# A change to a kernel

A Trainium2 kernel in raw Bass. Each change is traced through the code before it is run; then its result is given, and at the end why.

## The inputs

From the reference program:

~~~python
kernel_name = 'mk_prb_d1_jaxref_r8_52eec8'
~~~

The reference program's inputs, by name, type and shape:

~~~text
L0_attn_x: float32 [8, 1024, 128]
L0_attn_W_qkv: float32 [128, 384]
L0_attn_W_o: float32 [128, 128]
L0_ffn_centroids: float32 [8, 128]
L0_ffn_ln_g: float32 [8, 128]
L0_ffn_ln_b: float32 [8, 128]
L0_ffn_w1: float32 [8, 512, 128]
L0_ffn_b1: float32 [8, 512]
L0_ffn_w2: float32 [8, 128, 512]
L0_ffn_b2: float32 [8, 128]
~~~

## The kernel

This version passes the check below. Parts that the changes do not touch are left out, as marked.

~~~python
import concourse.bass as bass
from concourse import mybir
from contextlib import ExitStack
F32, BF16 = mybir.dt.float32, mybir.dt.bfloat16
I32, U32 = mybir.dt.int32, mybir.dt.uint32
ALU = mybir.AluOpType
ACT = mybir.ActivationFunctionType
AX = mybir.AxisListType.X
def reach(eng, sem, value):
    if value > 0:
        eng.wait_ge(sem, value)
def moe_attention_kernel(nc, x, w_qkv, w_o, centroids, ln_g, ln_b, w1, b1, w2, b2, out):
    B, L, D = x.shape
    E, F, _ = w1.shape
    P = 128
    H = 16
    DK = D // H
    NCH = L // P
    NT = B * NCH
    NTOK = B * L
    HALF = B // 2
    NQ = NT // HALF
# ... lines 23 to 38 left out
    assert RT >= NTOK // P + 1
# ... lines 40 to 42 left out
    STEPS = [(0, 0, B // 2), (0, B // 2, B)] + [(c, 0, B) for c in range(1, NCH)]
    RAW = 3
    x_v = x.rearrange("b (c p) d -> p c b d", p=P)
    slots_d = nc.dram_tensor("slots_d", ((E * RT + 1) * P, ROW), F32, kind="Internal").ap()
    out_v = out.rearrange("b (c p) d -> p c b d", p=P)
    slots_v = slots_d.rearrange("(k p) r -> p k r", p=P)
    out_rows = out.rearrange("b l d -> (b l) d")
    ctx = ExitStack()
    with ctx:
        def sb(name, shape, dt=F32):
            return ctx.enter_context(nc.sbuf_tensor(name, shape, dt))
        def sem(name):
            return ctx.enter_context(nc.semaphore(name))
        S = {}
        def s(name):
            if name not in S:
                S[name] = sem(name)
            return S[name]
        def bcast(v, axis, n):
# ... lines 62 to 70 stand in the diff
        wqkv = sb("wqkv", [P, 3 * D])
        wo = sb("wo", [P, D])
        ident = sb("ident", [P, P])
        causal = sb("causal", [P, CH])
        headmask = sb("headmask", [P, P])
        gmask = sb("gmask", [P, J * DK])
        eps = sb("eps", [P, 1])
        junk = sb("junk", [P, 1])
        small = sb("small", [E * FC + 3 * E, D])
        NSM = E * FC + 3 * E
        smallT = sb("smallT", [P, 2 * 32])
# ... lines 82 to 89 stand in the diff
        rstd = sb("rstd", [P, NT])
        nmr = sb("nmr", [P, NT])
        qx = sb("qx", [P, 2, HALF, J, P])
        qT = sb("qT", [P, 2, HALF * P])
        kT = sb("kT", [P, 2, HALF * P])
        kn = sb("kn", [P, 2, HALF * D])
        sq = sb("sq", [P, HALF * D])
        kvar = sb("kvar", [P, HALF * H])
        kstd = sb("kstd", [P, HALF * H])
        krs = sb("krs", [P, HALF * H])
        vp = sb("vp", [P, HALF * D])
        vz = sb("vz", [P, 2, NC, HALF, G, PAIRS, J * DK])
        TW = NC * PAIRS * CH
        pr = sb("pr", [P, 2, G, PAIR * TW])
        y = sb("y", [P, 2, HALF * P])
        SW = J * DK
        GW = 64
        state = sb("state", [P, B, GW])
# ... lines 108 to 114 stand in the diff
        aff = sb("aff", [P, NT, E])
        rt1 = sb("rt1", [P, BATCH, E])
        rank = sb("rank", [P, BATCH, E])
        scan = sb("scan", [P, 2, BATCH, E], BF16)
        total = sb("total", [P, NT, E], BF16)
        wide = sb("wide", [P, NS * E])
        eidf = wide[:, :].rearrange("p (k e) -> p k e", e=E)
        ohb = sb("ohb", [P, NT, E], BF16)
        ones_v = sb("ones_v", [P, P])
        notbefore = sb("notbefore", [P, P], BF16)
        onesb = sb("onesb", [P, P], BF16)
        desc = sb("desc", [P, E])
        iot_i = sb("iot_i", [P, NS], I32)
        iotk = sb("iotk", [P, NS])
        cnt = sb("cnt", [P, 2, E])
        cnt_i = sb("cnt_i", [P, E], I32)
        before = sb("before", [P, E, E])
# ... lines 132 to 144 left out
        xs = rows[:, 0:DEEP, :]
# ... lines 146 to 148 left out
        assert NS * E >= 4 * D
# ... lines 150 to 153 left out
        BANK = 512
        sc = ctx.enter_context(nc.psum_tensor("sc", [P, G * BANK], F32))
        SC = [sc[:, g * BANK:(g + 1) * BANK] for g in range(G)]
        fab = ctx.enter_context(nc.psum_tensor("fab", [P, 2 * BANK], F32))
        FA, FB = fab[:, 0:BANK], fab[:, BANK:2 * BANK]
        banks = [FA, FB]
        Y = [ctx.enter_context(nc.psum_tensor(f"y_bank{i}", [P, BANK], F32)) for i in range(2)]
        XA, XB = SC[2], SC[3]
        RANK = HALF * GW
        def own_columns(up, par, c):
            v = vz[CH * up:CH * (up + 1), par, c, 0, 0, 0, 2 * DK * up:2 * DK * up + DK]
            return bass.AP(tensor=vz, offset=v.offset,
                           ap=[[2 * NC * HALF * G * PAIRS * SW, CH], [PAIRS * SW, HALF * G], [SW + DK, PAIRS], [1, DK]])
        def values_of(up, c):
            return vp[CH * c:CH * (c + 1), :].rearrange("p (q j d) -> p q j d", j=J, d=DK)[:, :, 2 * up:2 * up + 2, :]
        def by_act(h):
# ... lines 170 to 177 stand in the diff
        def load_experts(eng, regs, i):
            eng.load(regs, eid_i[0:1, RING * i:RING * i + RING + 4])
            return [eng.snap(r, min_val=0, max_val=E - 1) for r in regs]
# ... lines 181 to 205 stand in the diff
                sp.wait_ge(s("zero_ready"), 2)
                sp.dma_start(slots_d[E * RT * P:(E * RT + 1) * P, :], empty[:, :]).then_inc(s("tails"), 16)
                sp.wait_ge(s("tail_ready"), 1)
                regs = [sp.alloc_register(f"tail{e}") for e in range(E)]
                sp.load(regs, tail_i[0:1, 0:E])
                for e in range(E):
                    row = sp.snap(regs[e], min_val=0, max_val=((E - 1) * RT + RT - 1) * P)
                    sp.dma_start(slots_d[bass.ds(row, P), :], empty[:, :]).then_inc(s("tails"), 16)
            for st, (c, lo, hi) in enumerate(STEPS[:2]):
                sp.dma_start(xin[:, c, lo:hi, :], x_v[:, c, lo:hi, :]).then_inc(s(f"x_in{st}"), 16)
            sp.dma_start(wqkv[:, :], w_qkv).then_inc(s("wqkv_in"), 16)
            sp.dma_start(small[0:E * FC, :], b1.rearrange("e (c p) -> (e c) p", p=P)).then_inc(s("small_in"), 16)
            sp.dma_start(small[E * FC:E * FC + E, :], centroids).then_inc(s("small_in"), 16)
            sp.dma_start(small[E * FC + E:E * FC + 2 * E, :], ln_g).then_inc(s("small_in"), 16)
# ... lines 220 to 247 stand in the diff
            def load_slots(i):
                last = min(RING, NS - RING * i)
                sp.load(tiles[0:last], place_i[0:1, RING * i:RING * i + last])
                for j in range(last):
                    k = RING * i + j
                    a = k % DEEP
                    tile = sp.snap(tiles[j], min_val=0, max_val=E * RT)
                    reach(sp, s(f"out_done{a}"), 16 * (k // DEEP))
                    sp.dma_start(xs[:, a, :], slots_v[:, bass.ds(tile, 1), :]).then_inc(s(f"se_in{a}"), 16)
            sp.wait_ge(s("eid_ready"), 1)
            sp.wait_ge(s("tails"), 16 * (E + 1))
            for a in range(2):
                sp.wait_ge(s(f"scattered{a}"), 16 * NT // 2)
            load_slots(0)
            store_quad(NQ - 2)
# ... lines 263 to 265 left out
            for a in range(DEEP):
                sp.wait_ge(s(f"out_done{a}"), 16 * ((NS - a + DEEP - 1) // DEEP))
        @block.gpsimd
        def _(pool):
# ... lines 270 to 289 left out
            pool.iota(iot_i[:, :], [[1, NS]], base=0, channel_multiplier=0).then_inc(s("pool_m"), 1)
            pool.iota(id_i[:, :].rearrange("p (c b) -> p c b", b=B), [[P, NCH], [L, B]], base=0,
                      channel_multiplier=1).then_inc(s("pool_m"), 1)
            pool.iota(tail0_i[:, :], [[RT * P, E]], base=0, channel_multiplier=0).then_inc(s("pool_m"), 1)
            pool.wait_ge(s("zero_ready"), 1)
            pool.memset(empty[:, D + 2:D + 3].bitcast(I32), NTOK).then_inc(s("zero_ready"), 1)
            pool.wait_ge(s("pool_m"), 8)
            pool.wait_ge(s("lnx_dve"), 2)
            for c in range(NC):
                pool.memset(vz[:, 1, c, :, :, :, :], 0.0).then_inc(s("vz_zero1"), 1)
            pool.wait_ge(s("vz_zero1"), NC)
            sent = [0]
            def ln_norm(st, tiles):
                c = STEPS[st][0]
# ... lines 304 to 310 stand in the diff
                pool.wait_ge(s("v_sb"), n + 1)
                reach(pool, s("av_ps"), 2 * (n - 1))
                if n == 0:
                    pool.wait_ge(s("vz_zero0"), NC)
                reach(pool, s("pr_even"), min(2 * n, ROUTED))
                for a in range(2):
                    reach(pool, s(f"scattered{a}"), 16 * ((sent[0] + 1 - a) // 2))
                pool.tensor_copy(own_columns(0, n % 2, 0), values_of(0, 0))
                pool.tensor_copy(own_columns(1, n % 2, 1), values_of(1, 1)).then_inc(s("vz_own"), 1)
                pool.wait_ge(s("vz_own"), n + 1)
            def mask_scores(h):
                pool.wait_ge(s("se_sb"), h + 1)
                pv = pr[:, h % 2, 0, :].rearrange("p (j t) -> p j t", t=CH)
                pool.tensor_tensor(pv, pv, bcast(causal[:, :], 1, PAIR * TW // CH), ALU.mult).then_inc(s("pr_even"), 1)
            def send_rows(count):
                for t in range(sent[0], min(NT, sent[0] + count)):
                    if t % BATCH == 0:
                        pool.wait_ge(s("route_done"), t // BATCH + 1)
                        pool.wait_ge(s("rows_done"), t // BATCH + 1)
                    pool.indirect_dma_start(slots_d, bass.IndirectOffsetOnAxis(ap=pos_i[:, t:t + 1], axis=0),
                                            rows[:, t, :], None)\
                        .then_inc(s(f"scattered{t % 2}"), 16)
                    sent[0] = t + 1
            def state_middle(n):
                half = n % 2
# ... lines 336 to 339 left out
                else:
                    pool.tensor_tensor(smid[:, :, :], state[:, half * HALF:(half + 1) * HALF, :], dstate[:, 0, :, :],
                                       ALU.add).then_inc(s("smid_ready"), 1)
            def state_end(n):
                half = n % 2
                pool.wait_ge(s("smid_ready"), n + 1)
                reach(pool, s("intera_ps"), n - 1)
                pool.tensor_tensor(state[:, half * HALF:(half + 1) * HALF, :], smid[:, :, :], dstate[:, 1, :, :],
                                   ALU.add).then_inc(s("state_ready"), 1)
            values_own(0)
            for h in range(ROUTED):
# ... lines 351 to 358 left out
                if h % 2 == 0:
                    if n > 3:
                        send_rows(1)
                    if n + 1 < NCH:
                        ln_norm(n + 2, range(4))
                        ln_norm(n + 2, (4,))
                    else:
                        pool.wait_ge(s("q_ps"), n + 2)
                        send_rows(1)
                else:
                    if n + 1 >= NCH:
                        send_rows(1)
                    if n + 1 < LATE:
                        values_own(n + 1)
# ... lines 373 to 382 stand in the diff
            def scatter_out(k):
                a = k % DEEP
                pool.wait_ge(s("ye_ready"), k + 1)
                pool.indirect_dma_start(out_rows,
                                        bass.IndirectOffsetOnAxis(ap=xs[:, a, D + 2:D + 3].bitcast(U32), axis=0),
                                        ye[:, a, :], None, bounds_check=NTOK - 1, oob_is_err=False,
                                        compute_op=ALU.add).then_inc(s(f"out_done{a}"), 16)
            for k in range(NS):
                scatter_out(k)
        @block.scalar
        def _(act):
            def ln_root(st):
                c, lo, hi = STEPS[st]
                act.wait_ge(s("mv_ready"), st + 1)
                if c >= 2:
                    act.wait_ge(s("rstd_ready"), c)
                nc.scalar.activation(std[:, c % 2, lo:hi], mv[:, c * B + lo:c * B + hi, 1], ACT.Sqrt, bias=eps[:, 0:1])\
                    .then_inc(s("std_ready"), 1)
            def ln_norm(st, tiles):
                c = STEPS[st][0]
# ... lines 403 to 409 stand in the diff
                act.wait_ge(s("xT_ps"), u + 1)
                nc.scalar.activation(xT[:, HALF * u:HALF * (u + 1), :],
                                     bank[:, :].rearrange("p (i t) -> p i t", t=P), ACT.Copy).then_inc(s("xT_sb"), 1)
            def affT_copy(b):
                act.wait_ge(s("affT_ps"), b + 1)
                reach(act, s("aff_ps"), b)
                nc.scalar.activation(affT[:, :], Y[0][:, :], ACT.Copy).then_inc(s("affT_sb"), 1)
            def q_expand(n, j):
                if j == 0:
                    act.wait_ge(s("qT_sb") if n else s("q_ps"), n + 1)
                    reach(act, s("sc_ps"), 2 * (n - 1))
                q = qT[:, n % 2, :] if n else FA
                ins = nc.scalar.activation(qx[:, n % 2, :, j, :], q.rearrange("p (i t) -> p i t", t=P), ACT.Copy,
                                           scale=gmask[:, j * DK:j * DK + 1])
                if j == J - 1:
                    ins.then_inc(s("qx_sb"), 1)
            def q_copy(n):
                act.wait_ge(s("q_ps"), n + 1)
                reach(act, s("inter_ps"), n - 1)
                nc.scalar.activation(qT[:, n % 2, :], FA, ACT.Copy).then_inc(s("qT_sb"), 1)
# ... lines 430 to 433 left out
            def k_root(n):
                act.wait_ge(s("kvar_ready"), n + 1)
                reach(act, s("krs_ready"), n)
                nc.scalar.activation(kstd[:, :], kvar[:, :], ACT.Sqrt, scale=1.0 / DK, bias=eps[:, 0:1])\
                    .then_inc(s("kstd_ready"), 1)
            def second_root(b):
                act.wait_ge(s("var2_ready"), b + 1)
                tiles = slice(b * BATCH, (b + 1) * BATCH)
                nc.scalar.activation(tmp_nt2[:, tiles], tmp_nt[:, tiles], ACT.Sqrt, bias=eps[:, 0:1])\
                    .then_inc(s("std2_ready"), 1)
            def score_copy(h):
                act.wait_ge(s("sc_ps"), h + 1)
# ... lines 446 to 459 left out
            def small_copy():
                act.wait_ge(s("small_ps"), 1)
                nc.scalar.activation(smallT[:, 0:NSM], Y[1][:, 0:NSM], ACT.Copy).then_inc(s("small_sb"), 1)
            def kT_copy(n):
                act.wait_ge(s("kT_ps"), n + 1)
                reach(act, s("sc_ps"), 2 * (n - 1))
# ... lines 466 to 470 left out
            def y_copy(n):
                act.wait_ge(s("av_ps"), 2 * n + 2)
                reach(act, s("out_ps"), n - 1)
                nc.scalar.activation(y[:, n % 2, :], Y[n % 2][:, :], ACT.Copy).then_inc(s("y_sb"), 1)
            def w1_copy(e):
                act.wait_ge(s("w1_ps"), e + 1)
                nc.scalar.activation(wts[:, WE * e:WE * e + F], XA, ACT.Copy, scale=gT[:, e:e + 1])\
                    .then_inc(s("w1_sb"), 1)
            def w2_copy(e):
                act.wait_ge(s("w2_ps"), e + 1)
                act.wait_ge(s("v_ps"), 2 * e + 2)
                nc.scalar.activation(wts[:, WE * e + F:WE * (e + 1)], XB, ACT.Copy).then_inc(s("w2_sb"), 1)
# ... lines 483 to 491 left out
                q_expand(0, j)
            k_square(0)
            xT_copy(1, Y[0])
            k_root(0)
            score_copy(0)
            q_copy(0)
            values_across(0)
            kT_copy(1)
            for h in range(NH):
                n = h // 2
                more = n + 1 < NQ
                norm = n + 1 < NCH
                if h % 2 == 0:
                    if h and by_act(h):
# ... lines 506 to 517 stand in the diff
                else:
                    if more:
                        k_root(n + 1)
                        q_expand(n + 1, 1)
                    if by_act(h):
                        score_copy(h)
                    if norm:
                        ln_norm(n + 2, (5, 6))
                    if more:
                        q_expand(n + 1, 2)
                        q_expand(n + 1, 3)
                    if n < 8 and n % 2 == 1:
                        affT_copy(n // 2)
                    if n and n + 2 < NQ:
                        kT_copy(n + 2)
# ... lines 533 to 535 left out
                    elif n - 7 < E:
# ... lines 537 to 540 left out
                    if more:
                        values_across(n + 1)
                    if more and n + 1 >= LATE:
# ... lines 544 to 554 left out
            def se_relu(k, e):
                act.wait_ge(s("h_ps"), k + 1)
                reach(act, s("d_ps"), k - 1)
                for c in range(FC):
                    last = nc.scalar.activation(ht[:, k % 2, c * P:(c + 1) * P], inner(k)[:, c * P:(c + 1) * P],
                                                ACT.Relu, bias=b1T[:, bass.ds(e * FC + c, 1)])
# ... lines 561 to 590 left out
        def _(dve):
# ... lines 592 to 597 left out
            nc.vector.memset(onesb[:, :], 1.0)
            for e in range(E):
                nc.vector.memset(base[:, e:e + 1], float(e * RT))
            nc.vector.memset(eid_i[:, 0:2], 0)
            nc.vector.memset(eid_i[:, NS + 2:NS + RING], 0)
            for e in range(E):
                nc.vector.memset(desc[:, e:e + 1], float(E - e))
                nc.vector.memset(before[:, e, e:E], 0.0)
                if e:
                    nc.vector.memset(before[:, e, 0:e], 1.0)
            nc.vector.memset(smallT[:, NSM:2 * 32], 0.0).then_inc(s("small_sb"), 1)
            nc.vector.memset(rows[:, :, D + 3], 0.0)
            for c in range(NC):
                nc.vector.memset(vz[:, 0, c, :, :, :, :], 0.0).then_inc(s("vz_zero0"), 1)
            def ln_stats(st, tiles):
# ... lines 613 to 619 stand in the diff
                c, lo, hi = STEPS[st]
                dve.wait_ge(s("stats_done"), st + 1)
                for b in range(lo, hi):
                    last = nc.vector.bn_aggr(mv[:, c * B + b, :], stats[:, c % 2, b, :])
                last.then_inc(s("mv_ready"), 1)
            def ln_inverse(st):
                c, lo, hi = STEPS[st]
                dve.wait_ge(s("std_ready"), st + 1)
                nc.vector.reciprocal(rstd[:, c * B + lo:c * B + hi], std[:, c % 2, lo:hi]).then_inc(s("rstd_ready"), 1)
                dve.wait_ge(s("rstd_ready"), st + 1)
            def ln_shift(st):
                c, lo, hi = STEPS[st]
                nc.vector.scalar_tensor_tensor(out=nmr[:, c * B + lo:c * B + hi], in0=mv[:, c * B + lo:c * B + hi, 0],
                                               scalar=-1.0, in1=rstd[:, c * B + lo:c * B + hi], op0=ALU.mult,
                                               op1=ALU.mult).then_inc(s("nmr_ready"), 1)
            def ln_norm(st, tiles):
# ... lines 636 to 642 stand in the diff
            ln_moments(0)
            dve.wait_ge(s("pool_m"), 8)
            nc.vector.tensor_reduce(out=gmask[:, :], in_=headmask[:, :].rearrange("p (g k) -> p k g", g=G), axis=AX,
                                    op=ALU.add).then_inc(s("masks_ready"), 1)
            ln_inverse(0)
            ln_shift(0)
            ln_norm(0, (2, 3))
            ln_stats(1, range(*STEPS[1][1:]))
            ln_moments(1)
            dve.wait_ge(s("wqkv_in"), 16)
            wk = wqkv[:, D:2 * D].rearrange("p (h d) -> p h d", d=DK)
            link(nc.vector.tensor_reduce(out=tmp_nt[:, 0:H], in_=wk, axis=AX, op=ALU.add))
            link(nc.vector.tensor_scalar(tmp_nt[:, 0:H], tmp_nt[:, 0:H], 1.0 / DK, None, ALU.mult))
            nc.vector.tensor_tensor(wk, wk, bcast(tmp_nt[:, 0:H], 2, DK), ALU.subtract).then_inc(s("wqkv_ready"), 1)
            ln_inverse(1)
            ln_shift(1)
            ln_norm(1, (6, 7))
            nc.vector.tensor_reduce(out=smask[:, :], in_=headmask[:, :].rearrange("p (g k) -> p k g", k=GW), axis=AX,
                                    op=ALU.add)
            def kT_copy(n):
                dve.wait_ge(s("kT_ps"), n + 1)
                reach(dve, s("sc_ps"), 2 * (n - 1))
# ... lines 665 to 669 left out
            def k_var(n):
                dve.wait_ge(s("sq_ready"), n + 1)
                nc.vector.tensor_reduce(out=kvar[:, :], in_=sq[:, :].rearrange("p (h d) -> p h d", d=DK), axis=AX,
                                        op=ALU.add).then_inc(s("kvar_ready"), 1)
# ... lines 674 to 676 left out
            def v_scale(n, bank):
                dve.wait_ge(s("v_ps"), n + 1)
# ... lines 679 to 685 left out
            def score_mask(h):
                dve.wait_ge(s("sc_ps"), h + 1)
# ... lines 688 to 699 left out
                reach(dve, s("state_ready"), min(n, NQ - 2))
                chunks = NC if n < NQ - 2 else 1
                nc.vector.tensor_tensor(dstate[:, 0:chunks, :, :],
                                        fab[:, :].rearrange("p (c w) -> p c w", w=BANK)[:, 0:chunks, 0:HALF * GW]
                                        .rearrange("p c (i k) -> p c i k", k=GW),
                                        bcast(bcast(smask[:, :], 1, HALF), 1, chunks), ALU.mult).then_inc(s("dst_sb"), 1)
            def state_steps(n):
                st = state[:, (n % 2) * HALF:(n % 2 + 1) * HALF, :]
                dve.wait_ge(s("dst_sb"), n + 1)
                reach(dve, s("inter_ps"), n)
                nc.vector.tensor_tensor(smid[:, :, :], st, dstate[:, 0, :, :], ALU.add).then_inc(s("smid_ready"), 1)
                if n < NQ - 2:
                    dve.wait_ge(s("smid_ready"), n + 1)
                    reach(dve, s("intera_ps"), n - 1)
                    nc.vector.tensor_tensor(st, smid[:, :, :], dstate[:, 1, :, :], ALU.add).then_inc(s("state_ready"), 1)
# ... lines 715 to 723 stand in the diff
                for c in range(FC):
                    last = nc.vector.scalar_tensor_tensor(out=w1raw[:, e % RAW, c, :], in0=w1raw[:, e % RAW, c, :], scalar=1.0,
                                                          in1=lbb[:, e, :], op0=ALU.mult, op1=ALU.mult,
                                                          accum_out=fold[:, c:c + 1])
                link(last)
                nc.vector.tensor_tensor(b1T[:, e * FC:(e + 1) * FC], smallT[:, e * FC:(e + 1) * FC], fold[:, :],
                                        ALU.add).then_inc(s("b1_fold"), 1)
            def over_e(v):
                return bcast(v, 2, E)
            def over_t(v, n=NT):
                return bcast(v, 1, n)
            def aff_copy(b):
                dve.wait_ge(s("aff_ps"), b + 1)
                nc.vector.tensor_copy(aff[:, b * BATCH:(b + 1) * BATCH, :].rearrange("p (g i) e -> p i g e", g=G),
                                      Y[0][:, :].rearrange("p (i g r) -> p i g r", i=HALF, g=G)[:, :, :, 0:E])\
                    .then_inc(s("aff_sb"), 1)
            def choose(b):
                tiles = slice(b * BATCH, (b + 1) * BATCH)
                dve.wait_ge(s("aff_sb"), b + 1)
                link(nc.vector.tensor_reduce(out=rows[:, tiles, D + 1], in_=aff[:, tiles, :], axis=AX, op=ALU.max))
                link(nc.vector.tensor_tensor(rt1[:, :, :], aff[:, tiles, :], over_e(rows[:, tiles, D + 1]), ALU.is_ge))
# ... lines 745 to 747 left out
            def count(b):
# ... lines 749 to 751 left out
                while step < BATCH:
# ... lines 753 to 755 left out
                    ins = nc.vector.tensor_tensor(nxt[:, step:BATCH, :], cur[:, step:BATCH, :],
                                                  cur[:, 0:BATCH - step, :], ALU.add)
# ... lines 758 to 763 left out
                if b:
                    dve.wait_ge(s("counted"), b)
                    nc.vector.tensor_tensor(cur, cur, over_t(total[:, first - 1, :], BATCH), ALU.add)\
                        .then_inc(s("counted"), 1)
            def second_norm(b):
                tiles = slice(b * BATCH, (b + 1) * BATCH)
                link(nc.vector.tensor_tensor(tmp_nt[:, tiles], rstd[:, tiles], rstd[:, tiles], ALU.mult))
                nc.vector.tensor_tensor(tmp_nt[:, tiles], tmp_nt[:, tiles], mv[:, tiles, 1], ALU.mult)\
                    .then_inc(s("var2_ready"), 1)
            def second_rstd(b):
                tiles = slice(b * BATCH, (b + 1) * BATCH)
                dve.wait_ge(s("std2_ready"), b + 1)
                nc.vector.reciprocal(rows[:, tiles, D], tmp_nt2[:, tiles]).then_inc(s("rows_done"), 1)
            def ranks(b):
                dve.wait_ge(s("rank_ps"), b + 1)
                if b == NB - 1:
                    link(nc.vector.tensor_scalar(cnt_i[:, :], FA[:, RANK + BATCH * E:RANK + BATCH * E + E], float(P - 1), None, ALU.add))
                nc.vector.tensor_tensor(rank[:, :, :], FA[:, RANK:RANK + BATCH * E].rearrange("p (t e) -> p t e", e=E),
                                        ohb[:, b * BATCH:(b + 1) * BATCH, :], ALU.mult).then_inc(s("rank_sb"), 1)
            def places(b):
                tiles = slice(b * BATCH, (b + 1) * BATCH)
                dve.wait_ge(s("rank_sb"), b + 1)
                link(nc.vector.tensor_reduce(out=top[:, tiles], in_=rank[:, :, :], axis=AX, op=ALU.add))
                nc.vector.tensor_copy(pos_i[:, tiles], top[:, tiles]).then_inc(s("route_done"), 1)
            def tiles_of_experts():
                nc.vector.scalar_tensor_tensor(out=tail_i[:, :], in0=cnt_i[:, :], scalar=float(1 - P), in1=tail0_i[:, :],
                                               op0=ALU.add, op1=ALU.add).then_inc(s("tail_ready"), 1)
# ... lines 791 to 794 left out
                link(nc.vector.tensor_reduce(out=cnt[:, 1, :], in_=ahead[:, :, :], axis=AX, op=ALU.add))
                link(nc.vector.tensor_tensor(cnt[:, 1, :], cnt[:, 0, :], cnt[:, 1, :], ALU.add))
            def slots_begun():
                link(nc.vector.tensor_scalar(cnt[:, 0, :], cnt[:, 0, :], -1.0, float(RT), ALU.mult, ALU.add))
                link(nc.vector.tensor_tensor(eidf, over_t(cnt[:, 1, :], NS), bcast(iotk[:, :], 2, E), ALU.is_le))
            def experts_of_slots():
                link(nc.vector.tensor_reduce(out=place[:, 0:NS], in_=eidf, axis=AX, op=ALU.add))
# ... lines 802 to 804 left out
            def slots_placed():
                link(nc.vector.tensor_reduce(out=place[:, 0:NS], in_=eidf, axis=AX, op=ALU.add))
                link(nc.vector.tensor_tensor(place[:, 0:NS], place[:, 0:NS], iotk[:, :], ALU.add))
# ... lines 808 to 815 left out
            def se_weights(k, e):
                reach(dve, s("d_ps"), k - 2)
                nc.vector.tensor_copy(ws[:, k % 3, :], wts[:, bass.ds(e * WE, WE)]).then_inc(s("ws_ready"), 1)
            def se_shift(k, e):
# ... lines 820 to 822 left out
                nc.vector.scalar_tensor_tensor(out=yb[:, k % 2, :], in0=b2b[:, e, :], scalar=xs[:, a, D + 1:D + 2],
                                               in1=xs[:, a, 0:D], op0=ALU.mult, op1=ALU.add).then_inc(s("yb_ready"), 1)
            def se_result(k):
# ... lines 826 to 829 left out
                nc.vector.scalar_tensor_tensor(out=ye[:, a, :], in0=banks[k % 2][:, 0:D],
                                               scalar=xs[:, a, D + 1:D + 2], in1=yb[:, k % 2, :], op0=ALU.mult,
                                               op1=ALU.add).then_inc(s("ye_ready"), 1)
# ... lines 833 to 835 left out
            ln_stats(2, range(4, B))
# ... lines 837 to 839 left out
            v_scale(0, Y[1])
            nc.vector.tensor_scalar(notbefore[:, :], ones_v[:, :], 1.0, None, ALU.subtract)
            nc.vector.tensor_copy(iotk[:, :], iot_i[:, :])
            nc.vector.tensor_copy(rows[:, :, D + 2].bitcast(I32), id_i[:, :])
            for h in range(NH):
                n = h // 2
                more = n + 1 < NQ
                norm = n + 1 < NCH
                stat = n + 2 < NCH
                if h % 2 == 0:
# ... lines 850 to 864 left out
                    if stat:
                        ln_stats(n + 3, range(4))
                    if n in (2, 4, 6):
                        second_norm(n // 2 - 1)
                        choose(n // 2 - 1)
                    if n in (3, 5, 7, 9):
                        places(n // 2 - 1)
                    if n == LATE:
                        tiles_of_experts()
                    if n == LATE + 1:
                        slots_begun()
                    if n == LATE + 2:
                        experts_of_slots()
                    if n == LATE + 3:
# ... lines 879 to 885 stand in the diff
                else:
                    if more:
                        k_var(n + 1)
                    score_mask(h)
                    if more:
                        k_rstd(n + 1)
                        v_scale(n + 1, FB)
# ... lines 893 to 904 stand in the diff
                        e = load_experts(dve, regs, 0)
                    if n in (2, 4, 6, 8):
                        count(n // 2 - 1)
                        second_rstd(n // 2 - 1)
                    if stat:
                        ln_stats(n + 3, range(4, B))
                        ln_moments(n + 3)
                    if n < 8 and n % 2 == 1:
                        aff_copy(n // 2)
                    if n == 7:
                        second_norm(NB - 1)
                        choose(NB - 1)
            se_scale(2)
            result(NQ - 1)
            dve.wait_ge(s("sc_ps"), NH)
            dve.wait_ge(s("b2_in"), 16)
# ... lines 921 to 934 left out
        def _(pe):
# ... lines 936 to 941 left out
            def small_transpose():
                pe.wait_ge(s("small_in"), 64)
                nc.tensor.transpose(Y[1][:, 0:NSM], small[:, :], ident[0:NSM, 0:NSM]).then_inc(s("small_ps"), 1)
            def x_transpose(u, bank):
                pe.wait_ge(s("lnx_act") if u < 2 else s("lnx_pool"), u + 1 if u < 2 else u - 1)
                if u >= 2 and u % 2:
                    pe.wait_ge(s("lnx_act"), u // 2 + 2)
                if u < 2 or u % 2:
                    pe.wait_ge(s("lnx_dve"), u + 1 if u < 2 else u // 2 + 2)
                for i in range(HALF):
                    last = nc.tensor.transpose(bank[:, i * P:(i + 1) * P], rows[:, HALF * u + i, 0:D], ident[:, :])
                last.then_inc(s("xT_ps"), 1)
            def affinities(b):
                n = 2 * b + 1
                pe.wait_ge(s("res_ready"), n)
                pe.wait_ge(s("xT_sb"), HALF * (b + 1))
                pe.wait_ge(s("small_sb"), 2)
                for g in range(G):
                    u = G * b + g
                    last = mm(Y[0][32 * g:32 * (g + 1), :], cenT, xT[:, HALF * u:HALF * (u + 1), :]
                              .rearrange("p i t -> p (i t)"), start=True, stop=True)
                last.then_inc(s("affT_ps"), 1)
            def affinities_back(b):
                pe.wait_ge(s("affT_sb"), b + 1)
                for i in range(HALF):
                    last = nc.tensor.transpose(Y[0][:, i * P:(i + 1) * P], affT[:, i * P:(i + 1) * P], ident[:, :])
                last.then_inc(s("aff_ps"), 1)
            def turned(n):
                if n + 1 < NCH:
                    pe.wait_ge(s("xT_sb"), 2 * n + 4)
                elif n - 7 < E:
                    pe.wait_ge(s("w1_sb"), n - 6)
                    pe.wait_ge(s("w2_sb"), n - 6)
            def q_project(n):
                if n:
                    pe.wait_ge(s("dst_sb"), n)
                if n in (4, 6, 8, 10):
                    pe.wait_ge(s("rank_sb"), n // 2 - 1)
                mm(FA, wqkv[:, 0:D], xT[:, HALF * n:HALF * (n + 1), :].rearrange("p i t -> p (i t)"), start=True,
                   stop=True).then_inc(s("q_ps"), 1)
            def kT_project(n):
                if n == 1:
                    pe.wait_ge(s("kn_sb"), 1)
                elif n:
# ... lines 986 to 996 left out
            def v_project(n, bank):
# ... lines 998 to 1001 left out
                last.then_inc(s("v_ps"), 1)
            def w1_transpose(e):
                pe.wait_ge(s(f"w_in{e % RAW}"), 32 * (e // RAW + 1))
                for c in range(FC):
                    last = nc.tensor.transpose(XA[:, c * P:(c + 1) * P], w1raw[:, e % RAW, c, :], ident[:, :])
                last.then_inc(s("w1_ps"), 1)
            def w2_transpose(e):
                for c in range(FC):
                    last = nc.tensor.transpose(XB[:, c * P:(c + 1) * P], w2raw[:, e % RAW, c * P:(c + 1) * P], ident[:, :])
                last.then_inc(s("w2_ps"), 1)
# ... lines 1012 to 1023 left out
            def scores(h):
# ... lines 1025 to 1043 left out
                last.then_inc(s("sc_ps"), 1)
            def bank_y_free(n):
                reach(pe, s("res_ready"), n - 1)
                if n % 2 == 0 and 2 <= n <= 8:
                    pe.wait_ge(s("aff_sb"), n // 2)
            def inter_first(n):
                half = n % 2
                if n >= 2:
# ... lines 1052 to 1054 left out
                    for i in range(HALF):
                        for a in range(P // GW):
                            r = slice(GW * a, GW * (a + 1))
                            last = mm(Y[half][r, i * P:i * P + CH], state[r, half * HALF + i, :],
                                      qT[r, half, i * P:i * P + CH], start=(i == 0), stop=False)
                    last.then_inc(s("intera_ps"), 1)
            def inter_second(n):
                half = n % 2
                pe.wait_ge(s("smid_ready"), n + 1)
                pe.wait_ge(s("qT_sb"), n + 1)
                for i in range(HALF):
                    for a in range(P // GW):
                        r = slice(GW * a, GW * (a + 1))
                        last = mm(Y[half][r, i * P + CH:(i + 1) * P], smid[r, i, :], qT[r, half, i * P + CH:(i + 1) * P],
                                  start=False, stop=False)
                last.then_inc(s("inter_ps"), 1)
            def products(h):
                n = h // 2
                half = n % 2
# ... lines 1074 to 1080 left out
                for b in range(PAIR):
# ... lines 1082 to 1084 left out
                    for c in range(NC):
                        for p in range(PAIRS):
                            for g in range(G):
                                k = b * TW + (c * PAIRS + p) * CH
                                last = mm(Y[half][SW * g:SW * (g + 1), i * P + CH * c:i * P + CH * (c + 1)],
                                          vz[:, half, c, i, g, p, :], pr[:, h % 2, g, k:k + CH],
# ... lines 1091 to 1093 left out
            def output(n):
                pe.wait_ge(s("y_sb"), n + 1)
                for i in range(HALF):
                    last = mm(Y[n % 2][:, i * D:(i + 1) * D], y[:, n % 2, i * P:(i + 1) * P], wo[:, :], start=True, stop=True)
                last.then_inc(s("out_ps"), 1)
# ... lines 1099 to 1110 left out
            x_transpose(0, SC[0])
            keep_busy(9)
            pe.wait_ge(s("wqkv_in"), 16)
            pe.wait_ge(s("xT_sb"), 1)
            q_project(0)
            pe.wait_ge(s("wqkv_ready"), 1)
            kT_project(0)
            x_transpose(1, Y[0])
            k_transpose(0)
            v_project(0, Y[1])
            pe.wait_ge(s("wo_in"), 16)
            for n in range(NQ):
                more = n + 1 < NQ
                norm = n + 1 < NCH
                scores(2 * n)
# ... lines 1126 to 1140 stand in the diff
                if n < 8 and n % 2 == 1:
                    affinities(n // 2)
                if more:
# ... lines 1144 to 1151 stand in the diff
                    affinities_back(n // 2)
                if more:
                    pe.wait_ge(s("so_sb"), 2 * n + 2)
                    if norm:
                        x_transpose(2 * n + 2, XA)
                        x_transpose(2 * n + 3, XB)
                    else:
                        w1_transpose(n - 7)
                        w2_transpose(n - 7)
                if n == 0:
                    small_transpose()
                    kT_project(2)
                if more:
                    state_step(n + 1)
                    inter_second(n)
# ... lines 1167 to 1172 left out
            def se_up(k):
# ... lines 1174 to 1176 left out
                for c in range(FC):
                    last = mm(inner(k)[:, c * P:(c + 1) * P], ws[:, k % 3, c * P:(c + 1) * P], xsT[:, k % 2, :],
                              start=True, stop=True)
                last.then_inc(s("h_ps"), 1)
            def se_down(k):
                pe.wait_ge(s("ht_sb"), k + 1)
                reach(pe, s("ye_ready"), k - 1)
                for c in range(FC):
                    last = mm(banks[k % 2][:, 0:D], ht[:, k % 2, c * P:(c + 1) * P],
                              ws[:, k % 3, F + c * D:F + (c + 1) * D], start=(c == 0), stop=(c == FC - 1))
# ... lines 1187 to 1190 left out
            output(NQ - 1)
# ... lines 1192 to 1221 left out
~~~

## The check

Each version is built for the chip and then run in the instruction-level simulator with its race detector on. The run must end, and the outputs must be finite and agree with the reference within bounds. A version can fail by a data race, a semaphore race, a deadlock, NaN or inf, wrong values, a read of memory that it has not written, or a refusal by the build. The simulator fills memory that was never written with NaN and refuses most reads of bytes that still belong to an earlier tile.

## Change 1, to the kernel above

~~~diff
--- before.py
+++ after.py
@@ -62,9 +62,14 @@
             shape = list(v.shape)
             return v.unsqueeze(axis).to_broadcast(shape[:axis] + [n] + shape[axis:])
         WE = F + FC * D
-        tokens = sb("tokens", [P, 3 * WE])
-        xin = tokens[:, 0:2 * B * D].rearrange("p (a b d) -> p a b d", a=2, b=B)
-        ws = tokens[:, :].rearrange("p (a w) -> p a w", a=3)
+        CW = B * D
+        tokens = sb("tokens", [P, NCH * CW])
+        xin = tokens[:, :].rearrange("p (c b d) -> p c b d", c=NCH, b=B)
+        b2b = tokens[:, 0:E * D].rearrange("p (e d) -> p e d", d=D)
+        lbb = tokens[:, CW:CW + E * D].rearrange("p (e d) -> p e d", d=D)
+        ws = tokens[:, 2 * CW:2 * CW + 3 * WE].rearrange("p (a w) -> p a w", a=3)
+        WSC = 2 + (3 * WE + CW - 1) // CW
+        assert E * D <= CW and WSC <= NCH - 1
         rows = sb("rows", [P, NT, ROW])
         xT = sb("xT", [P, NT, P])
         wts = xT[:, :, :].rearrange("p t k -> p (t k)")
@@ -82,8 +87,6 @@
         b1T = sb("b1T", [P, E * FC])
         cenT = smallT[:, E * FC:E * FC + 32]
         gT = smallT[:, E * FC + E:E * FC + 2 * E]
-        b2b = sb("b2b", [P, E, D])
-        lbb = sb("lbb", [P, E, D])
         stats = sb("stats", [P, 2, B, 6])
         mv = sb("mv", [P, NT, 2])
         std = sb("std", [P, 2, B])
@@ -108,7 +111,6 @@
         smid = sb("smid", [P, HALF, GW])
         dstate = sb("dstate", [P, NC, HALF, GW])
         smask = sb("smask", [P, GW])
-        res = sb("res", [P, 2, HALF, D])
         w1raw = sb("w1raw", [P, RAW, FC, D])
         w2raw = sb("w2raw", [P, RAW, F])
         affT = sb("affT", [P, HALF * P])
@@ -170,8 +172,8 @@
             return 1 if h < ROUTED else 0
         def inner(k):
             return SC[2 + k % 2] if k else FA
-        def out_early(n):
-            return n % 2 == 1 and n < 9
+        def ranked(n):
+            return n in (3, 5, 7, 9)
         block = ctx.enter_context(nc.Block())
         def expert_registers(eng):
             return [eng.alloc_register(f"expert{j}") for j in range(RING + 4)]
@@ -181,25 +183,14 @@
         @block.sync
         def _(sp):
             def load_tokens(c):
-                if c == 2:
-                    sp.wait_ge(s("lnx_act"), 2)
-                if c > 2:
-                    sp.wait_ge(s("lnx_act"), c)
-                    sp.wait_ge(s("lnx_pool"), 2 * (c - 2))
-                if c >= 2:
-                    sp.wait_ge(s("lnx_dve"), c)
-                sp.dma_start(xin[:, c % 2, :, :], x_v[:, c, :, :]).then_inc(s(f"x_in{c + 1}"), 16)
-            def load_resid(n):
-                half = n % 2
-                reach(sp, s(f"attn_out{half}"), 16 * (n // 2))
-                sp.dma_start(res[:, half, :, :], x_v[:, n // 2, half * HALF:(half + 1) * HALF, :])\
-                  .then_inc(s(f"resid_in{half}"), 16)
-            def load_expert(e):
+                sp.dma_start(xin[:, c, :, :], x_v[:, c, :, :]).then_inc(s(f"x_in{c + 1}"), 16)
+            def load_w1(e):
                 reach(sp, s("w1_ps"), e - RAW + 1)
-                reach(sp, s("w2_ps"), e - RAW + 1)
                 reach(sp, s("b1_fold"), e - RAW + 1)
                 sp.dma_start(w1raw[:, e % RAW, :, :], w1.rearrange("e (c p) d -> p e c d", p=P)[:, e, :, :])\
                   .then_inc(s(f"w_in{e % RAW}"), 16)
+            def load_w2(e):
+                reach(sp, s("w2_ps"), e - RAW + 1)
                 sp.dma_start(w2raw[:, e % RAW, :], w2.rearrange("e d f -> d e f")[:, e, :])\
                   .then_inc(s(f"w_in{e % RAW}"), 16)
             def fill_tails():
@@ -220,28 +211,34 @@
             sp.dma_start(small[E * FC + 2 * E:NSM, :], ln_b).then_inc(s("small_in"), 16)
             load_tokens(1)
             sp.dma_start(wo[:, :], w_o).then_inc(s("wo_in"), 16)
-            load_resid(0)
-            load_resid(1)
             load_tokens(2)
+            load_tokens(3)
             def store_quad(n):
                 c, half = n // 2, n % 2
                 sp.wait_ge(s("res_ready"), n + 1)
-                sp.dma_start(out_v[:, c, half * HALF:(half + 1) * HALF, :], res[:, half, :, :])\
+                sp.dma_start(out_v[:, c, half * HALF:(half + 1) * HALF, :], xin[:, c, half * HALF:(half + 1) * HALF, :])\
                   .then_inc(s(f"attn_out{half}"), 16)
+            def stored(quads):
+                for half in range(2):
+                    sp.wait_ge(s(f"attn_out{half}"), 16 * ((quads + 1 - half) // 2))
             for n in range(NQ - 1):
-                if n + 3 < NCH:
-                    load_tokens(n + 3)
+                e = n - 5 if 5 <= n < 5 + RAW else n - 9 + RAW if n >= 9 and n - 9 + RAW < E else None
+                sp.wait_ge(s("q_ps"), n + 2)
+                if n + 4 < NCH:
+                    load_tokens(n + 4)
+                if n == 6:
+                    stored(n - 1)
+                    sp.dma_start(lbb, ln_b.partition_broadcast(P)).then_inc(s("lb_in"), 16)
+                if n == 8:
+                    stored(n - 1)
+                    sp.dma_start(b2b, b2.partition_broadcast(P)).then_inc(s("b2_in"), 16)
+                if e is not None:
+                    load_w1(e)
                 if n:
                     store_quad(n - 1)
-                    load_resid(n + 1)
-                if n == 2:
-                    sp.dma_start(lbb[:, :, :], ln_b.partition_broadcast(P)).then_inc(s("lb_in"), 16)
-                if n == 4:
-                    sp.dma_start(b2b[:, :, :], b2.partition_broadcast(P)).then_inc(s("b2_in"), 16)
-                if 3 <= n < 3 + RAW:
-                    load_expert(n - 3)
-                if n >= 9 and n - 9 + RAW < E:
-                    load_expert(n - 9 + RAW)
+                sp.wait_ge(s("v_ps"), n + 2)
+                if e is not None:
+                    load_w2(e)
                 if n == LATE + 1:
                     fill_tails()
             tiles = [sp.alloc_register(f"tile{j}") for j in range(RING)]
@@ -304,7 +301,7 @@
                 pool.wait_ge(s("rstd_ready"), st + 1)
                 for b in tiles:
                     t = c * B + b
-                    last = pool.tensor_scalar(rows[:, t, 0:D], xin[:, c % 2, b, :], mv[:, t, 0:1], rstd[:, t:t + 1],
+                    last = pool.tensor_scalar(rows[:, t, 0:D], xin[:, c, b, :], mv[:, t, 0:1], rstd[:, t:t + 1],
                                               ALU.subtract, ALU.mult)
                 last.then_inc(s("lnx_pool"), 1)
             def values_own(n):
@@ -373,10 +370,12 @@
                     if n >= 3:
                         send_rows(2)
             for n in range(LATE, NQ):
+                pool.wait_ge(s("sc_ps"), 2 * n + 1)
+                send_rows(1)
                 pool.wait_ge(s("av_ps"), 2 * n)
                 send_rows(2)
                 pool.wait_ge(s("av_ps"), 2 * n + 1)
-                send_rows(5)
+                send_rows(4)
             assert sent[0] == NT
             for half in range(2):
                 pool.wait_ge(s(f"attn_out{half}"), 16 * NCH)
@@ -403,7 +402,7 @@
                 act.wait_ge(s("nmr_ready"), st + 1)
                 for b in tiles:
                     t = c * B + b
-                    last = nc.scalar.activation(rows[:, t, 0:D], xin[:, c % 2, b, :], ACT.Identity, bias=nmr[:, t:t + 1],
+                    last = nc.scalar.activation(rows[:, t, 0:D], xin[:, c, b, :], ACT.Identity, bias=nmr[:, t:t + 1],
                                                 scale=rstd[:, t:t + 1])
                 last.then_inc(s("lnx_act"), 1)
             def xT_copy(u, bank):
@@ -506,12 +505,15 @@
                         score_copy(h)
                     if norm:
                         ln_root(n + 2)
+                    if more and not ranked(n):
+                        q_copy(n + 1)
                     if n:
                         y_copy(n - 1)
                     if more:
                         kn_copy(n + 1)
+                        if ranked(n):
+                            q_copy(n + 1)
                         k_square(n + 1)
-                        q_copy(n + 1)
                         q_expand(n + 1, 0)
                     if n in (2, 4, 6, 8):
                         second_root(n // 2 - 1)
@@ -613,7 +615,7 @@
                 c, lo, hi = STEPS[st]
                 dve.wait_ge(s(f"x_in{st}"), 16)
                 for b in tiles:
-                    last = nc.vector.bn_stats(stats[:, c % 2, b, :], xin[:, c % 2, b, :])
+                    last = nc.vector.bn_stats(stats[:, c % 2, b, :], xin[:, c, b, :])
                 if tiles[-1] == hi - 1:
                     last.then_inc(s("stats_done"), 1)
             def ln_moments(st):
@@ -636,7 +638,7 @@
                 c = STEPS[st][0]
                 for b in tiles:
                     t = c * B + b
-                    last = nc.vector.tensor_scalar(rows[:, t, 0:D], xin[:, c % 2, b, :], mv[:, t, 0:1], rstd[:, t:t + 1],
+                    last = nc.vector.tensor_scalar(rows[:, t, 0:D], xin[:, c, b, :], mv[:, t, 0:1], rstd[:, t:t + 1],
                                                    ALU.subtract, ALU.mult)
                 last.then_inc(s("lnx_dve"), 1)
             ln_stats(0, range(*STEPS[0][1:]))
@@ -715,9 +717,9 @@
             def result(n):
                 half = n % 2
                 dve.wait_ge(s("out_ps"), n + 1)
-                dve.wait_ge(s(f"resid_in{half}"), 16 * (n // 2 + 1))
-                nc.vector.tensor_tensor(res[:, half, :, :], Y[n % 2][:, :].rearrange("p (i d) -> p i d", d=D),
-                                        res[:, half, :, :], ALU.add).then_inc(s("res_ready"), 1)
+                x_rows = xin[:, n // 2, half * HALF:(half + 1) * HALF, :]
+                nc.vector.tensor_tensor(x_rows, Y[half][:, :].rearrange("p (i d) -> p i d", d=D), x_rows, ALU.add)\
+                    .then_inc(s("res_ready"), 1)
             def b1_fold(e):
                 dve.wait_ge(s("w1_ps"), e + 1)
                 dve.wait_ge(s("lb_in"), 16)
@@ -879,7 +881,7 @@
                         places_of_slots()
                     if n == LATE + 4:
                         slots_placed()
-                    if n and out_early(n):
+                    if n:
                         result(n - 1)
                     if n >= 8 and n + 1 < NQ:
                         b1_fold(n - 8)
@@ -893,12 +895,12 @@
                     if n == NQ - 1:
                         dve.wait_ge(s("w1_sb"), E)
                         dve.wait_ge(s("w2_sb"), E)
+                        for half in range(2):
+                            dve.wait_ge(s(f"attn_out{half}"), 16 * WSC)
                         se_weights(0, e[2])
                         se_weights(1, e[3])
                         se_scale(0)
                         se_scale(1)
-                    if n and not out_early(n):
-                        result(n - 1)
                     if n == NQ - 2:
                         regs = expert_registers(dve)
                         dve.wait_ge(s("eid_ready"), 1)
@@ -1126,15 +1128,17 @@
                 if n == 0:
                     kT_project(1)
                     state_step(0)
-                else:
+                elif more and not ranked(n):
+                    q_project(n + 1)
+                if n:
                     products(2 * n - 1)
-                if n in (3, 5, 7, 9):
+                if ranked(n):
                     rank_tokens(n // 2 - 1)
                 if more:
                     k_transpose(n + 1)
-                if n and out_early(n):
+                if n:
                     output(n - 1)
-                if more:
+                if n == 0 or ranked(n):
                     q_project(n + 1)
                 scores(2 * n + 1)
                 products(2 * n)
@@ -1144,8 +1148,6 @@
                     v_project(n + 1, FB)
                 else:
                     inter_second(n)
-                if n and not out_early(n):
-                    output(n - 1)
                 if n and n + 2 < NQ:
                     kT_project(n + 2)
                 if n < 8 and n % 2 == 1:
~~~

### Trace

1. Hunks in order.
 - `tokens` grows to `[P, NCH*CW]`. `xin` becomes one region per chunk, with `b2b` over chunk 0, `lbb` over chunk 1 and `ws` from chunk 2.
 - The separate `b2b`, `lbb` and `res` go; `ranked(n)` replaces `out_early`.
 - SP: `load_tokens` loses its `lnx_*` waits and `load_resid` goes with its `attn_out` wait. Expert loads split, `stored()` is new, and each trip gains `q_ps` and `v_ps` waits.
 - LN readers on Pool, ACT and DVE index `xin[:, c]`.
 - Pool: late `send_rows` split 1+2+4, with a new `sc_ps` wait.
 - ACT: `q_copy(n+1)` moves. DVE: `result` adds into `xin`, always in the even half, and there is a new `attn_out` wait before `se_weights`.
 - PE: `q_project(n+1)` and `output(n-1)` move earlier.

2. Sizes. With D=128, the `n - 7 < E` and `norm` branches fit NCH=8, NQ=16, E=8, B=8, HALF=4. `NSM` within 64 and the 32-column `cenT` fit FC=4, F=512. So WE=1024 and CW=1024, and `WSC = 2 + (3072+1023)//1024 = 5`. The assert holds: 1024<=1024 and 5<=7. `tokens` goes from 12 KiB to 32 KiB, while `b2b`, `lbb` and `res` give back 12 KiB, so growth is 8 KiB. Several allocations are left out, so the total cannot be formed.

3. Are the dropped load waits needed? Each chunk now has its own bytes, so no load overwrites an earlier chunk. Chunks 1 to 3 are issued up front. Chunk n+4 is issued on SP trip n (n=0..3), after `q_ps >= n+2`. DVE reads chunk n+2 on its trip n through `ln_stats(n+3)`, behind `x_in{n+3}`. Chunk 4 is issued on SP trip 0 and first read on DVE trip 2. No cycle forms.

4. May `result(n)` overwrite x in place while `ln_norm` still reads it? `result(n)` waits `out_ps >= n+1`. That output descends from `x_transpose(n, ...)`, which waits the normalisers: for u=3, `lnx_pool` 2, `lnx_act` 3 and `lnx_dve` 3. DVE itself waited for the load and for `stats_done`. Its four tiles are exactly those of quad n. Ordered, and the operands are one PSUM and one SBUF input, which VectorE may take.

5. Overlay of `lbb` at SP n=6: `stored(5)` waits half 0 at 16*(6//2)=48 and half 1 at 16*(5//2)=32. Issued by then are quads 0..4: three on half 0 and two on half 1. The waits equal everything issued, so partial counts cannot mix. Chunk 1 is quads 2 and 3, both stored. At n=8, `stored(7)` waits 64 and 48; issued are quads 0..6, four and three. `b2b` covers quads 0 and 1. Both overlays are closed by these waits.

6. Expert loads. n=5,6,7 give e=0,1,2; n=9..13 give e=3..7. `w1_transpose(0)` is PE trip 7; e=3 is loaded on SP trip 9 and used on PE trip 10. At n=9 `load_w1(3)` needs `w1_ps>=1` (PE trip 7) and `b1_fold>=1` (DVE trip 8). At n=13, e=7 needs 5 of each, from trips 11 and 12. `w_in` reaches 32 only with both halves, and the next `load_w1` on that slot waits a `w1_ps` posted after PE passed that 32. No deadlock or ambiguous count.

7. PE order. Unranked `q_project(n+1)` now precedes `products(2n-1)` and waits `dst_sb >= n+1`. Could DVE be held up behind those products? `inter_second(n)`, at the end of PE trip n-1, already waited `smid_ready >= n+1`, which follows `dst_sb` n+1. It also waited `qT_sb >= n+1`, so FA has been read out. xT for quad n+1 was covered by an earlier `turned`. For n=3,5,7,9 the projection stays after `rank_tokens`, as `rank_sb` requires. The bank of `k_transpose` is in left-out lines.

8. ACT order. Unranked `q_copy(n+1)` before `y_copy(n-1)` needs `q_ps` n+2, which PE now issues before its products, and `inter_ps` n, already posted. In ranked trips `y_copy` comes first, matching `output(n-1)` before `q_project`. `result(n-1)` in DVE's even half waits `out_ps` n, now issued before `scores(2n+1)`; nothing visible depends in reverse.

9. Pool's split totals 7 rows per trip, as before (2+5), and `sc_ps >= 2n+1` is posted without any late Pool work. Nothing there.

10. The `ws` overlay. On trip 15 DVE does `dve.wait_ge(s(f"attn_out{half}"), 16 * WSC)`, so 80 per half, then `se_weights(0, ...)` and `se_weights(1, ...)` write chunks 2 and 3; the third slot is chunk 4. The aim is that stores of quads 0..9 are complete. Which stores can be in flight then? After `stored(7)` on SP trip 8 nothing waits a store: the removed `load_resid` carried `reach(sp, s(f"attn_out{half}"), 16 * (n // 2))`, which used to hold SP until the same half's previous store was complete. SP now issues quads 8, 10, 12 on `attn_out0` (by trip 13) and 7, 9, 11, 13 on `attn_out1`, with `res_ready`, `q_ps` and `v_ps` between them. None of those says a store has finished.

11. So does 80 identify quad 8? On half 0 the first four stores give 64, known complete. The remaining 16 can come from quad 8's engines or from quads 10 and 12. The Trainium skill's DMA page says completion is not FIFO per issuing engine, and that when two DMAs in flight share a semaphore, early engine completions of the later one can fill the count. On half 1, 48 is known and 80 needs two more stores, with quads 7, 9, 11 and 13 all eligible. Different increments can therefore meet this wait.

12. Does another line order it? DVE's nearby waits `w1_sb` and `w2_sb` descend from weight loads and transposes, with no store completion in the chain beyond the trip 6 and 8 `stored`. Pool's `16 * NCH` wait covers all stores but DVE does not depend on it here. SP issues the stores up to quad 14 without regard to DVE's wait. The later stores are unordered with the wait, so the fault stands on every schedule as a matter of ordering. The data consequence, `ws` overwriting a chunk whose store still reads it, needs unlucky timing.

13. Weighing. Overlays of `lbb` and `b2b`, in-place residuals and the moved matmuls close by printed lines. The wait for 80 does not: it asks for a middle count of a semaphore with several stores outstanding. The forecast is a semaphore race reported on `attn_out`. The remaining doubt is whether the detector treats stores on one SP queue as ordered, in which case the version would likely pass.

Verdict before the run: it fails with a semaphore race (chance of passing: 36 in 100).

### Result

The version passed the check. It also gave the right result on a Trainium2 chip.

## Why change 1 passed

A near version failed with a semaphore race:

~~~text
SemaphoreRace: SP (I-98) waits for semaphore $113 attn_out0 >= 32, which can be met by SP (I-79) (incremented it to 32) and also by SP (I-88) (incremented it to 48): on hardware the wait may pass after either.
~~~

From that version to this one:

~~~diff
--- before.py
+++ after.py
@@ -219,7 +219,7 @@
                 sp.dma_start(out_v[:, c, half * HALF:(half + 1) * HALF, :], xin[:, c, half * HALF:(half + 1) * HALF, :])\
                   .then_inc(s(f"attn_out{half}"), 16)
-            def stored(c):
+            def stored(quads):
                 for half in range(2):
-                    sp.wait_ge(s(f"attn_out{half}"), 16 * (c + 1))
+                    sp.wait_ge(s(f"attn_out{half}"), 16 * ((quads + 1 - half) // 2))
             for n in range(NQ - 1):
                 e = n - 5 if 5 <= n < 5 + RAW else n - 9 + RAW if n >= 9 and n - 9 + RAW < E else None
@@ -227,4 +227,10 @@
                 if n + 4 < NCH:
                     load_tokens(n + 4)
+                if n == 6:
+                    stored(n - 1)
+                    sp.dma_start(lbb, ln_b.partition_broadcast(P)).then_inc(s("lb_in"), 16)
+                if n == 8:
+                    stored(n - 1)
+                    sp.dma_start(b2b, b2.partition_broadcast(P)).then_inc(s("b2_in"), 16)
                 if e is not None:
                     load_w1(e)
@@ -234,10 +240,4 @@
                 if e is not None:
                     load_w2(e)
-                if n == 6:
-                    stored(1)
-                    sp.dma_start(lbb, ln_b.partition_broadcast(P)).then_inc(s("lb_in"), 16)
-                if n == 8:
-                    stored(0)
-                    sp.dma_start(b2b, b2.partition_broadcast(P)).then_inc(s("b2_in"), 16)
                 if n == LATE + 1:
                     fill_tails()
~~~

The most exposed waits are the middle counts of `attn_out0` and `attn_out1`, on which several stores may be in flight.

The near version called `stored(1)` at the end of SP trip 6, after `store_quad(5)`. It waited for 32 when quads 0, 2 and 4 had brought the half 0 total to 48. The message names this: 32 can be met by I-79 or by I-88. Here `stored(n - 1)` stands before the trip's `store_quad`, and `16 * ((quads + 1 - half) // 2)` asks for 48 and 32 at n=6, and 64 and 48 at n=8. These equal everything issued, so no other increment can meet them.

DVE's wait for 80 is below the total, but `dve.wait_ge(s("w2_sb"), E)` stands before it. That value needs the last expert's weights (e=7), whose `load_w2` is issued on SP trip 13 after `store_quad(12)`. By the DMA page an increment lands only after every earlier write of its SDMA engine. Loads and stores here have 128 partitions outermost, so k=16 for both, and the full `w_in` count covers all sixteen engines. Stores up to quad 12 are then done: 112 and 96, both above 80. That the detector credits this same order is likely; no message states it.

The trace in hindsight. Step 12 went wrong: "with no store completion in the chain beyond the trip 6 and 8 `stored`". It named the weight loads and dismissed them without asking what their completion proves. Step 6 had already put e=7 on SP trip 13, and the code prints `store_quad(n - 1)` before `load_w2(e)`; PE waits for both halves in `w_in` at the head of `w1_transpose`, and `w1_sb` and `w2_sb` follow.

Step 11 cited that completion is not FIFO per issuing engine, but left out the same page's strongly ordered increment. The page's counterexample is a later k=1 DMA after one with k=16, whereas here both use all 16 engines. So quads 10 and 12, and quads 11 and 13 on half 1, are not rival increments when DVE reaches its wait: both counts are already past 80. Step 10's list of in-flight stores fails for the same reason, except for quad 13, whose store does not matter to the count of 80. Its "nothing waits a store" is false by the same order: on SP trip 13 `load_w1(7)` waits `w1_ps` 5, which needs `load_w2(4)`, issued on SP trip 10 after `store_quad(9)`. Step 5 was right about the two `stored` calls. Step 7 misplaced `inter_second(n)`: the printed loop calls it on PE trip n, after the unranked `q_project(n + 1)`, so at that projection PE has waited for `smid_ready` only to n, in `inter_second(n - 1)`; for `qT_sb` it has waited to n+1, in `state_step(n)` on PE trip n-1. The DVE order that posts `dst_sb` n+1 in time is in left-out lines; the pass shows that it holds.

To carry over. When a wait asks for less than the total issued on a DMA semaphore, check whether earlier waits of that engine already prove the count, including through a later DMA on the same queue where both use all sixteen SDMA engines. Where nothing does, and an increment beyond the count is ordered neither after the wait nor after the increments that the wait counts, as in the near version's `stored(1)`, the wait races; where the waiting engine is the one that issues those DMAs, as SP here, asking for everything issued so far removes the race.
